# A change to a kernel

A Trainium2 kernel in raw Bass. Each change is traced through the code before it is run; then its result is given, and at the end why.

## The inputs

The reference program's inputs, by name, type and shape:

~~~text
L0_attn_x: float32 [4, 2048, 256]
L0_attn_w_qkv: float32 [768, 256]
L0_attn_w_out: float32 [256, 256]
L0_ffn_w_router: float32 [8, 256]
L0_ffn_w_gate: float32 [512, 256]
L0_ffn_w_down: float32 [8, 256, 512]
L0_c: float32 [4, 256]
L0_wmod: float32 [256, 1536]
~~~

## The kernel

This version passes the check below. Parts that the changes do not touch are left out, as marked.

~~~python
from contextlib import ExitStack
import concourse.bass as bass
from concourse import mybir
F32 = mybir.dt.float32
BF16 = mybir.dt.bfloat16
F32R = mybir.dt.float32r
I32 = mybir.dt.int32
ALU = mybir.AluOpType
ACT = mybir.ActivationFunctionType
AX_X = mybir.AxisListType.X
P = 128
D = 256
DC = D // P
H = 16
DH = D // H
HC = H // DC
VW = 32
SW = DH + 1
SPLIT = ((0, 0), (0, 1), (1, 0))
BATCH = 4
SEQ = 2048
TOK = BATCH * SEQ
TILES = TOK // P
GT = 4
GROUPS = TILES // GT
GW = GT * P
E = 8
F = 512
FC = F // P
CAP = 1280
SLOTS = E * CAP
ROW = D + 4 + 3 * BATCH
PARTS = 3
BW = 256
BS = CAP // BW
BIG = 1.0e5
LN_EPS = 1e-5
DEN_EPS = 1e-6
NR = 29
def adaln_block(nc, x, wqkv, wo, wr, wg, wd, c, wmod, out, xe, mod_rows):
    with ExitStack() as ctx:
        def sb(name, shape, dt=F32):
            return ctx.enter_context(nc.sbuf_tensor(name, shape, dt))
        def ps(name):
            return ctx.enter_context(nc.psum_tensor(name, [P, 512], F32))
        def sem(name):
            return ctx.enter_context(nc.semaphore(name))
        X = sb("X", [P, TILES, D])
        Sm = sb("Sm", [P, 2, H, P])
        QT = sb("QT", [P, 2, DC, GW])
        QS = sb("QS", [P, 2, 2, 2, DC, P], F32R)
        KS = sb("KS", [P, 2, 2, DC, P], F32R)
        KT = sb("KT", [P, 2, DC, GW])
        VA = sb("VA", [P, 2, GT, H, SW])
        hT = sb("hT", [P, 2, DC, GW], F32R)
        N1 = sb("N1", [P, GT, D])
        w_d_lo = sb("w_d_lo", [P, FC, D], F32R)
        Hrow = sb("Hrow", [P, 2, GT, ROW])
        h2T = sb("h2T", [P, DC, GW])
        EX = sb("EX", [P, 2, GW])
# ... lines 61 to 73 left out
        MB = sb("MB", [P, BATCH, 3, D])
# ... lines 75 to 79 left out
        ident = sb("ident", [P, P])
        tri = sb("tri", [P, P])
        before = sb("before", [P, P], BF16)
# ... lines 83 to 100 left out
        st2 = sb("st2", [P, GT, 6])
        mv2 = sb("mv2", [P, GT, 2])
        vp2 = sb("vp2", [P, GT])
        rs2 = sb("rs2", [P, GT])
        nm2 = sb("nm2", [P, GT])
        nb2 = sb("nb2", [P, GT])
# ... lines 107 to 149 left out
        WD = [[wq_flat[:, k * 1024:(k + 1) * 1024].rearrange("p (f n) -> p f n", f=FC) for k in range(2)],
# ... lines 151 to 153 left out
        XT = [a.rearrange("p (k c n) -> p k c n", k=2, c=DC)
# ... lines 155 to 157 left out
        GB = [EXf[:, i * 512:(i + 1) * 512] for i in range(2)]
        desti = [sb(f"desti{i}", [P, 2], I32) for i in range(2)]
        PJ = [ps("PJ0"), ps("PJ1")]
        SC = [ps("SC0"), ps("SC1")]
        OB = ps("OB")
        SB = ps("SB")
        MA = ps("MA")
        MD = ps("MD")
# ... lines 166 to 193 left out
        h_lo = sem("h_lo")
# ... lines 195 to 213 left out
        op_full = sem("op_full")
        og_done = sem("og_done")
        x1_done = sem("x1_done")
        bn2 = sem("bn2")
        ag2 = sem("ag2")
        vpe2 = sem("vpe2")
        pow2 = sem("pow2")
        rstd2 = sem("rstd2")
        n2_ready = sem("n2_ready")
        h2_scaled = sem("h2_scaled")
        h2_done = sem("h2_done")
        h2t_full = sem("h2t_full")
        h2t_done = sem("h2t_done")
        lg_full = sem("lg_full")
        taken = sem("taken")
        route = sem("route")
        gexp = sem("gexp")
        pos_full = sem("pos_full")
        breath = sem("breath")
        sent = [sem("sent0"), sem("sent1")]
        rows_in = [sem(f"rows_in{i}") for i in range(BS)]
        wd_in = [sem("wd_in0"), sem("wd_in1")]
# ... lines 236 to 252 left out
        N_CONST = 16 + BATCH + 1
        block = ctx.enter_context(nc.Block())
        def at_least(eng, s, n):
            if not (isinstance(n, int) and n <= 0):
                eng.wait_ge(s, n)
        def run_slots(eng, slot, early=None, early_at=1):
            for it in (-1, 0, 1):
                for j in range(8):
                    slot(it, j, it * 8 + j)
                    if early and it == -1 and j == early_at:
                        early()
            with eng.Fori(2, TILES // 8 - 1) as it:
                for j in range(8):
                    slot(it, j, 24 + j)
            for it in (TILES // 8 - 1, TILES // 8):
                for j in range(8):
                    slot(it, j, it * 8 + j)
            for j in range(2):
                slot(TILES // 8 + 1, j, TILES + 8 + j)
        def tile_ok(n):
            return 0 <= n < TILES
        def group_ok(n):
            return 0 <= n < GROUPS
        def halves(it, back):
            return (it - back) // 2 if isinstance(it, int) else (it - back) // 2
        def headslot(r):
            return [2 * r, 2 * r + 1]
        @block.sync
        def _(sp):
# ... lines 282 to 300 left out
            for k in range(2):
                sp.wait_ge(sent[k], 128 * (GROUPS // 2))
            sp.wait_ge(av_done, TILES)
            sp.wait_ge(route, NR * GROUPS)
            def load_rows(ep, s, n):
                S = ep * (2 * BS) + s
                if n >= BS:
                    sp.wait_ge(ys_done, 2 * (S - BS) + 2)
                sp.dma_start(Xr[s % BS],
                             xe[bass.ds(S * BW, BW), :].rearrange("(a p) r -> p a r", p=P)
                             ).then_inc(rows_in[s % BS], 16)
            def load_wd(ep, k, n):
                if n >= 1:
                    sp.wait_ge(wd_hi, ep * 2 + k - 1)
                    sp.wait_ge(wd_lo, ep * 2 + k - 1)
                sp.dma_start(WD_raw[k].rearrange("p f n -> p (f n)"),
                             wd[bass.ds((ep * 2 + k) * P, P), :]).then_inc(wd_in[k], 16)
            def expert_pair(ep, n):
                for s in range(2 * BS):
                    if s % BS == 0:
                        load_wd(ep, s // BS, n)
                    load_rows(ep, s, 10 * n + s)
# ... lines 323 to 326 left out
        def _(pool):
            pool.memset(bhot[:], 0.0).then_inc(fills, 1)
            pool.memset(partmask[:], 1.0).then_inc(fills, 1)
            pool.memset(erow[:], 0.0).then_inc(fills, 1)
            pool.memset(ident[:], 1.0).then_inc(fills, 1)
            pool.memset(tri[:], 1.0).then_inc(fills, 1)
            pool.memset(headmask[:], 1.0).then_inc(fills, 1)
# ... lines 334 to 375 left out
            def breather(k):
                pool.tensor_tensor(idle[:, k:k + 1], mhalf[:, 0:1], mhalf[:, 0:1], ALU.add).then_inc(breath, 1)
            def slot_(it, j, n):
                T = it * 8 + j
                G = it * 2 + j // 4
                gn, q, gp, tp = n // 4, j % 4, (j // 4) % 2, j % 2
                if tile_ok(n + 1):
                    q1, g1 = (q + 1) % 4, (gp if q < 3 else 1 - gp)
                    pool.wait_ge(k_hi, T + 2)
                    pool.tensor_tensor(KS[:, 1 - tp, 1], KT[:, g1, :, q1 * P:(q1 + 1) * P],
                                       KS[:, 1 - tp, 0].bitcast(F32), ALU.subtract).then_inc(k_lo, 1)
                leaving = q < 2 and group_ok(gn - 3)
                if leaving and q == 0:
                    pool.wait_ge(route, NR * (G - 3) + NR)
                    if gn == 3:
                        pool.wait_ge(init_out, 16)
                def modulate():
                    hp = 1 - gp
                    if gn == 1 and q == 2:
                        pool.wait_ge(mb_in, 32)
                    b = halves(it, 0 if gp == 1 else 1)
                    pool.wait_ge(n2_ready, 4 * (G - 1) + 2 * (q - 1))
                    breather(2 * q - 4)
                    for t in (2 * q - 4, 2 * q - 3):
                        pool.tensor_tensor(Hrow[:, hp, t, 0:D], Hrow[:, hp, t, 0:D],
                                           MB[:, bass.ds(b, 1), 2, :].rearrange("p a d -> p (a d)"),
                                           ALU.mult).then_inc(h2_scaled, 1)
                    pool.wait_ge(h2_scaled, 4 * (G - 1) + 2 * (q - 1))
                    breather(2 * q - 3)
                    for t in (2 * q - 4, 2 * q - 3):
                        pool.tensor_tensor(Hrow[:, hp, t, 0:D], Hrow[:, hp, t, 0:D],
                                           MB[:, bass.ds(b, 1), 1, :].rearrange("p a d -> p (a d)"),
                                           ALU.add).then_inc(h2_done, 1)
                if q == 3 and group_ok(gn - 1) and gn != GROUPS:
                    modulate()
                def send():
                    for t in (2 * q, 2 * q + 1):
                        for k in range(2):
                            pool.indirect_dma_start(
                                xe, bass.IndirectOffsetOnAxis(sloti[:, k, t:t + 1], 0), Hrow[:, 1 - gp, t, :], None,
                                bounds_check=SLOTS - 1, oob_is_err=False).then_inc(sent[1 - gp], 16)
                if leaving and q == 1 and gn != GROUPS:
                    send()
                if tile_ok(n - 1):
                    pool.wait_ge(og_done, T)
                    xt = X[:, bass.ds(T - 1, 1), :].rearrange("p a d -> p (a d)")
                    pool.tensor_tensor(xt, xt, og[:], ALU.add).then_inc(x1_done, 1)
                if q == 2 and group_ok(gn - 1) and gn != GROUPS:
                    modulate()
                def deviations(rs, vp, nm, nb, s_vp, s_pow, s_rstd, count):
                    pool.wait_ge(s_vp, count)
                    pool.tensor_tensor(rs[:], vp[:], mhalf[:], ALU.pow).then_inc(s_pow, 1)
                    pool.wait_ge(s_pow, count)
                    pool.tensor_tensor(nb[:], nm[:], rs[:], ALU.mult).then_inc(s_rstd, 1)
                if q == 1 and group_ok(gn + 2):
                    deviations(rs1, vp1, nm1, nb1, vpe1, pow1, rstd1, G + 3)
                if q == 1 and group_ok(gn - 1):
                    deviations(rs2, vp2, nm2, nb2, vpe2, pow2, rstd2, G)
                if q == 0 and group_ok(gn + 1):
                    for cidx in range(DC):
                        pool.wait_ge(h_hi, 2 * (G + 1) + cidx + 1)
                        pool.tensor_tensor(hT[:, 1, cidx, :], hT_raw[:, cidx, :], hT[:, 0, cidx, :].bitcast(F32),
                                           ALU.subtract).then_inc(h_lo, 1)
                if leaving and (q == 0 or gn == GROUPS):
                    send()
            pool.wait_ge(consts, N_CONST)
            run_slots(pool, slot_)
            def down_lo(ep, k):
                pool.wait_ge(wd_hi, ep * 2 + k + 1)
                pool.tensor_tensor(WD[k][1], WD_raw[k], WD[k][0].bitcast(F32), ALU.subtract).then_inc(wd_lo, 1)
            def give_back(ep, s, n):
                S = ep * (2 * BS) + s
                if s % BS == 2 and not (n >= 100 and s >= BS):
                    down_lo(*((ep, 1) if s < BS else (ep + 1, 0)))
                if s % BS == 0 and n >= 1:
                    pool.wait_ge(y_sent[0], 32 * (ep * BS + (s + 1) // 2))
                    pool.wait_ge(y_sent[1], 32 * (ep * BS + s // 2))
                pool.wait_ge(breath, 4 * (GROUPS - 1) + S)
                pool.wait_ge(ys_done, 2 * S + 2)
                breather(4)
                for a in range(2):
                    pool.indirect_dma_start(
                        out, bass.IndirectOffsetOnAxis(desti[s % 2][:, a:a + 1], 0), Ys[s % 2][:, a, :], None,
                        bounds_check=TOK - 1, oob_is_err=False, compute_op=ALU.add).then_inc(y_sent[s % 2], 16)
            down_lo(0, 0)
            pool.wait_ge(stored, 16 * GROUPS)
            for s in range(2 * BS):
                give_back(0, s, s)
# ... lines 464 to 471 left out
        def _(act):
# ... lines 473 to 483 left out
            act.activation(saca[:, 0:DC, :], MA[:, 0:DC * BATCH].rearrange("p (a b) -> p a b", a=DC),
                           ACT.Copy).then_inc(mod_ev, 1)
            act.activation(saca[:, DC:2 * DC, :],
                           MA[:, DC * BATCH:2 * DC * BATCH].rearrange("p (a b) -> p a b", a=DC),
                           ACT.Copy, bias=1.0).then_inc(mod_ev, 1)
            act.wait_ge(w_in, 64)
            for dst, src in ((w_qkv, w_qkv_raw), (w_o, w_o_raw)):
                act.activation(dst[:, 0], src, ACT.Copy).then_inc(w_hi, 1)
            def early():
                act.activation(w_g[:, 0], w_g_raw, ACT.Copy).then_inc(w_hi, 1)
            def stage1_transposed(it, G, cidx, bcol):
                N = G + 1
                act.wait_ge(pj_full, 8 * N + 2)
                act.activation(hT_raw[:, cidx, :], PJ[cidx][:], ACT.Identity,
                               scale=saca[:, DC + cidx, bass.ds(bcol, 1)],
                               bias=saca[:, cidx, bass.ds(bcol, 1)]).then_inc(h_raw, 1)
            def stage1_hi(G):
                N = G + 1
                for cidx in range(DC):
                    act.wait_ge(h_raw, 2 * N + cidx + 1)
                    act.activation(hT[:, 0, cidx, :], hT_raw[:, cidx, :], ACT.Copy).then_inc(h_hi, 1)
            def stage1_qk(G, m, npar, n_next):
                N = G + 1
                act.wait_ge(pj_full, 8 * N + m + 3)
                if n_next == 0 and m == 0:
                    act.wait_ge(gb_split, 8)
                if n_next >= 1 or m >= 2:
                    act.wait_ge(phi_done, 4 * N + m - 1)
                if n_next >= 2:
                    act.wait_ge(av_done, 4 * (N - 1))
                dst = QT if m < 2 else KT
                act.activation(EX[:, m % 2, :], PJ[m % 2][:], ACT.Exp)
                act.activation(dst[:, npar, m % 2, :], PJ[m % 2][:], ACT.Relu).then_inc(pj_read, 1)
            def normalise(dst, t, xt, rs, nb, s_ready):
                act.activation(dst, X[:, bass.ds(xt, 1), :].rearrange("p a d -> p (a d)"), ACT.Identity,
                               scale=rs[:, t:t + 1], bias=nb[:, t:t + 1]).then_inc(s_ready, 1)
            def ln2_norm(it, G, gn, gp):
                act.wait_ge(rstd2, G)
                if gn >= 3:
                    act.wait_ge(sent[1 - gp], 128 * ((it - 1) if gp == 0 else it))
                for t in range(GT):
                    normalise(Hrow[:, 1 - gp, t, 0:D], t, (G - 1) * GT + t, rs2, nb2, n2_ready)
            def ln1_norm(G, gl):
                L = G + 2
                act.wait_ge(rstd1, L + 1)
                if gl >= 1:
                    act.wait_ge(h_lo, 2 * L)
                for t in range(GT):
                    normalise(N1[:, t, :], t, L * GT + t, rs1, nb1, n1_ready)
            def take(dst, s_full, G):
                act.wait_ge(s_full, G - 1)
                act.activation(dst[:], MD[:, 0:GT * E].rearrange("p (t e) -> p t e", t=GT),
                               ACT.Copy).then_inc(taken, 1)
            def next_tile_hi(T, q, gp, tp, n):
                q1, g1 = (q + 1) % 4, (gp if q < 3 else 1 - gp)
                act.wait_ge(phi_done, (T + 1 - q1) + 4)
                if n >= 1:
                    act.wait_ge(sc_full, 4 * T)
                for odd in range(2):
                    act.activation(QS[:, 1 - tp, 0, odd], QT[:, g1, :, q1 * P:(q1 + 1) * P], ACT.Copy,
                                   scale=parity[:, odd:odd + 1]).then_inc(q_hi, 1)
                act.activation(KS[:, 1 - tp, 0], KT[:, g1, :, q1 * P:(q1 + 1) * P], ACT.Copy).then_inc(k_hi, 1)
            def stage1_v(G, u, npar, n_next):
                N = G + 1
                act.wait_ge(pj_full, 8 * N + u + 7)
                if n_next >= 2:
                    act.wait_ge(av_done, 4 * (N - 1))
                act.activation(VA[:, npar, 2 * u:2 * u + 2, :, 0:DH],
                               PJ[u][:].rearrange("p (t h e) -> p t h e", t=2, h=H),
                               ACT.Copy).then_inc(pj_read, 1)
            def slot_(it, j, n):
                T = it * 8 + j
                G = it * 2 + j // 4
# ... lines 557 to 562 left out
                if tile_ok(n - 1):
                    act.wait_ge(av_done, T)
                    at_least(act, on_full, T - 1)
                    act.activation(OTs[:].rearrange("p a i -> p (a i)"), OB[:], ACT.Copy).then_inc(ot_done, 1)
                if q == 1 and group_ok(gn - 2):
                    take(lg, lg_full, G)
                if tile_ok(n + 1):
                    next_tile_hi(T, q, gp, tp, n)
                if q == 0 and group_ok(gn - 2):
                    for cidx in range(DC):
                        act.wait_ge(h2t_full, 2 * (G - 2) + cidx + 1)
                        if gn >= 3:
                            act.wait_ge(lg_full, G - 2)
                        act.activation(h2T[:, cidx, :], PJ[cidx][:], ACT.Copy).then_inc(h2t_done, 1)
                if tile_ok(n):
                    act.wait_ge(knt_full, T + 1)
                    at_least(act, state_full, T - 1)
                    act.activation(Kn[:, tp, :], MA[:, 0:D], ACT.Copy).then_inc(kn_done, 1)
                if stage1:
                    if q == 0:
# ... lines 583 to 589 left out
                    elif q == 2:
                        stage1_qk(G, 2, npar, nx)
                    else:
                        stage1_v(G, 0, npar, nx)
                if tile_ok(n - 1):
                    act.wait_ge(at_full, T)
                    at_least(act, op_full, T - 1)
                    act.activation(ATs[:, 0].rearrange("p c i -> p (c i)"), MA[:, 0:D], ACT.Copy).then_inc(at_hi, 1)
                if q == 2 and group_ok(gn - 1):
                    ln2_norm(it, G, gn, gp)
                if q == 3 and group_ok(gn + 2):
                    ln1_norm(G, gn + 2)
                if stage1:
                    if q == 0:
                        stage1_hi(G)
                    elif q == 1:
                        stage1_qk(G, 1, npar, nx)
                    elif q == 2:
                        stage1_qk(G, 3, npar, nx)
                    elif q == 3:
                        stage1_v(G, 1, npar, nx)
                if q == 2 and group_ok(gn - 2):
                    g = G - 2
                    act.wait_ge(route, NR * g + 8)
                    act.activation(ee[:], lp[:], ACT.Exp).then_inc(gexp, 1)
                    act.activation(e12[:, 1, :], m2[:], ACT.Exp).then_inc(gexp, 1)
            act.wait_ge(dve_setup, 2)
            act.wait_ge(mod_ev, 2)
            run_slots(act, slot_, early, 4)
            def hidden(ep, s, n):
                S = ep * (2 * BS) + s
                for hh in range(2):
                    act.wait_ge(gate_full, 2 * S + hh + 1)
                    if n >= 2:
                        act.wait_ge(hid_lo, 2 * (S - 2) + hh + 1)
                        act.wait_ge(y_full, S - 1)
                    f = slice(2 * hh, 2 * hh + 2)
                    act.activation(hid_raw[s % 2][:, f, :], SC[hh][:].rearrange("p (f n) -> p f n", f=2),
                                   ACT.Silu).then_inc(silu_done, 1)
                    act.wait_ge(silu_done, 2 * S + hh + 1)
                    act.activation(hid[s % 2][0][:, f, :], hid_raw[s % 2][:, f, :], ACT.Copy).then_inc(hid_hi, 1)
            def slots_hi(ep, s, n):
                S = ep * (2 * BS) + s
                act.wait_ge(xt_full, S + 1)
                if n >= 2:
                    act.wait_ge(gate_full, 2 * (S - 1))
                act.activation(XT[s % 2][:, 0].rearrange("p c n -> p (c n)"), PJ[s % 2][:],
                               ACT.Copy).then_inc(xt_hi, 1)
            def down_hi(ep, k, n):
                act.wait_ge(wd_in[k], 16 * (ep + 1))
                if n >= 1:
                    act.wait_ge(y_full, (ep * 2 + k - 1) * BS)
                act.activation(WD[k][0], WD_raw[k], ACT.Copy).then_inc(wd_hi, 1)
            def batches(ep, s, n):
                S = ep * (2 * BS) + s
                act.wait_ge(xt_full, S + 1)
                if n >= 2:
                    act.wait_ge(gb_full, S - 1)
                act.activation(ohT[s % 2][:], OB[0:PARTS * BATCH, 0:BW], ACT.Copy).then_inc(oh_done, 1)
            def gates(ep, s, n):
                S = ep * (2 * BS) + s
                act.wait_ge(gb_full, S + 1)
                if n >= 2:
                    act.wait_ge(ys_done, 2 * (S - 1))
                act.activation(GB[s % 2], SB[:], ACT.Copy).then_inc(gb_done, 1)
            def step_b(ep, s, n, last):
                if not (last and s >= 2 * BS - 2):
                    slots_hi(*((ep, s + 2) if s + 2 < 2 * BS else (ep + 1, s + 2 - 2 * BS)), n + 2)
                    batches(*((ep, s + 2) if s + 2 < 2 * BS else (ep + 1, s + 2 - 2 * BS)), n + 2)
                if not (last and s == 2 * BS - 1):
                    e1, s1 = (ep, s + 1) if s + 1 < 2 * BS else (ep + 1, 0)
                    gates(e1, s1, n + 1)
                    hidden(e1, s1, n + 1)
                if s % BS == 1 and not (last and s >= BS):
                    down_hi(*((ep, 1, n // 10) if s < BS else (ep + 1, 0, 1)))
# ... lines 665 to 678 left out
        def _(dve):
# ... lines 680 to 702 left out
                def part(ins):
                    nonlocal m
                    m += 1
                    ins.then_inc(gb_split, 1)
                    dve.wait_ge(gb_split, m)
# ... lines 708 to 719 left out
            def masked_scores(T, r, tp, n):
                dve.wait_ge(sc_full, 4 * T + r + 1)
                if r == 0 and n >= 2:
                    dve.wait_ge(av_done, T - 1)
                o = Sm[:, tp].rearrange("p (c s) i -> p c s i", c=DC)[:, :, 2 * r:2 * r + 2, :]
                dve.tensor_tensor(o, SC[r % 2][:].rearrange("p (c s i) -> p c s i", c=2, s=2),
                                  tri[:].unsqueeze(1).unsqueeze(1).to_broadcast([P, 2, 2, P]),
                                  ALU.mult).then_inc(sm_done, 1)
            def normalise_heads(T, between):
                on = MD[:].rearrange("p (h w) -> p h w", h=H)
                dve.wait_ge(on_full, T)
                dve.tensor_scalar(den[:].unsqueeze(2), on[:, :, DH:DH + 1], DEN_EPS, None, ALU.max).then_inc(den_done, 1)
                between(False)
                dve.wait_ge(den_done, T)
                dve.reciprocal(rden[:], den[:]).then_inc(rden_done, 1)
                between()
                dve.wait_ge(rden_done, T)
                at_least(dve, at_full, T - 1)
                dve.tensor_tensor(An[:], on[:, :, 0:DH], rden[:].unsqueeze(2).to_broadcast([P, H, DH]),
                                  ALU.mult).then_inc(an_done, 1)
            def attention_lo(T):
                dve.wait_ge(at_hi, T)
                dve.tensor_tensor(ATs[:, 1].rearrange("p c i -> p (c i)"), MA[:, 0:D],
                                  ATs[:, 0].rearrange("p c i -> p (c i)").bitcast(F32),
                                  ALU.subtract).then_inc(at_lo, 1)
            def next_tile_lo(T, q, gp, tp, between):
                q1, g1 = (q + 1) % 4, (gp if q < 3 else 1 - gp)
                for odd in range(2):
                    dve.wait_ge(q_hi, 2 * (T + 1) + odd + 1)
                    dve.scalar_tensor_tensor(QS[:, 1 - tp, 1, odd], QT[:, g1, :, q1 * P:(q1 + 1) * P],
                                             parity[:, odd:odd + 1], QS[:, 1 - tp, 0, odd].bitcast(F32),
                                             ALU.mult, ALU.subtract).then_inc(q_lo, 1)
                    between()
            def state(it, T, j):
                keep_it = carry[:].rearrange("p a b -> p (a b)")[:, bass.ds(it, 1)] if j == 7 else 1.0
                dve.wait_ge(state_full, T + 1)
                dve.scalar_tensor_tensor(Sbd[:, :, 0:SW], SB[:, 0:H * SW].rearrange("p (h w) -> p h w", h=H),
                                         keep_it, headmask[:], ALU.mult, ALU.mult).then_inc(sbd_done, 1)
            def phi(G, m, npar):
                N = G + 1
                dst = (QT if m < 2 else KT)[:, npar, m % 2, :]
                dve.wait_ge(pj_read, 6 * N + m + 1)
                dve.scalar_tensor_tensor(dst, dst, 1.0, EX[:, m % 2, :], ALU.add, ALU.min).then_inc(phi_done, 1)
            def ln_tail(st, mv, vp, nm, s_ag, s_vp, count):
                for t in range(GT):
                    dve.bn_aggr(mv[:, t, :], st[:, t, :]).then_inc(s_ag, 1)
                dve.wait_ge(s_ag, 4 * count)
                dve.tensor_scalar(nm[:].unsqueeze(2), mv[:, :, 0:1], -1.0, None, ALU.mult)
                dve.tensor_scalar(vp[:].unsqueeze(2), mv[:, :, 1:2], LN_EPS, None, ALU.add).then_inc(s_vp, 1)
            def ln1_stats(it, G, gp):
                L = G + 2
                xi = it + 2 if not isinstance(it, int) else it + 2
                dve.wait_ge(x_in[gp], 16 * xi)
                for t in range(GT):
                    dve.bn_stats(st1[:, t, :], X[:, bass.ds(L * GT + t, 1), :].rearrange("p a d -> p (a d)")
                                 ).then_inc(bn1, 1)
            revb = rev[:].unsqueeze(1).to_broadcast([P, GT, E])
            def wide(a):
                return a.unsqueeze(2).to_broadcast([P, GT, E])
            def done(ins):
                ins.then_inc(route, 1)
            def choose(g, k):
                if k == 0:
                    dve.wait_ge(taken, 2 * g + 1)
                else:
                    dve.wait_ge(route, NR * g + k)
                if k == 0:
                    done(dve.tensor_reduce(lmax[:], lg[:], AX_X, ALU.max))
                elif k == 1:
                    done(dve.tensor_tensor(lp[:], lg[:], wide(lmax[:]), ALU.subtract))
                elif k == 2:
                    done(dve.tensor_scalar(lp[:], lp[:], -104.0, None, ALU.max))
                elif k == 3:
                    done(dve.scalar_tensor_tensor(cand[:], lp[:], 0.0, revb, ALU.is_equal, ALU.mult))
                elif k == 4:
                    done(dve.tensor_reduce(rk[:, 0, :], cand[:], AX_X, ALU.max))
                elif k == 5:
                    done(dve.tensor_tensor(oh[:, 0], revb, wide(rk[:, 0, :]), ALU.is_equal))
                elif k == 6:
                    done(dve.scalar_tensor_tensor(lp2[:], oh[:, 0], -1.0e30, lp[:], ALU.mult, ALU.add))
                elif k == 7:
                    done(dve.tensor_reduce(m2[:], lp2[:], AX_X, ALU.max))
                elif k == 8:
                    done(dve.tensor_tensor(cand[:], lp2[:], wide(m2[:]), ALU.is_equal))
                elif k == 9:
                    done(dve.tensor_tensor(cand[:], cand[:], revb, ALU.mult))
                elif k == 10:
                    done(dve.tensor_reduce(rk[:, 1, :], cand[:], AX_X, ALU.max))
                elif k == 11:
                    done(dve.tensor_tensor(oh[:, 1], revb, wide(rk[:, 1, :]), ALU.is_equal))
                elif k == 12:
                    done(dve.tensor_tensor(mask[:], oh[:, 0], oh[:, 1], ALU.add))
            def place(it, g, pg, gn, k):
# ... lines 813 to 833 left out
                elif k == 4:
                    if gn >= 3:
                        dve.wait_ge(sent[1 - pg], 128 * ((it - 1) if pg == 0 else it))
                    done(dve.tensor_copy(sloti[:], slot[:]))
                    done(dve.scalar_tensor_tensor(gk[:], slot[:], BIG / 2, gk[:], ALU.is_lt, ALU.mult))
# ... lines 839 to 844 left out
                elif k == 8:
                    row = Hrow[:, pg].rearrange("p t r -> p r t")
                    done(dve.tensor_tensor(row[:, D:D + 2, :], gk[:],
                                           esum[:].unsqueeze(1).to_broadcast([P, 2, GT]), ALU.mult))
            def place_ids(it, pg):
                row = Hrow[:, pg].rearrange("p t r -> p r t")
                dve.tensor_scalar(row[:, D + 3:D + 4, :], rk[:, 0:1, :], -1.0, float(E), ALU.mult, ALU.add)
                dve.tensor_copy(row[:, D + 2:D + 3, :], tokf[:].unsqueeze(1))
                dve.tensor_copy(row[:, D + 4:ROW, :],
                                bhot[:, bass.ds(halves(it, 1), 1), :].rearrange("p a k -> p k a")
                                .to_broadcast([P, PARTS * BATCH, GT]))
            def slot_(it, j, n):
                T = it * 8 + j
                G = it * 2 + j // 4
                gn, q, gp = n // 4, j % 4, (j // 4) % 2
                npar = 1 - gp
                tp = j % 2
                stage1 = group_ok(gn + 1)
                small = [0]
                def between(from_q1=True):
                    if q == 1 and not from_q1:
                        return
                    k = small[0]
                    small[0] += 1
                    if group_ok(gn - 2):
                        if q == 1 and k < 13:
                            choose(G - 2, k)
                        if q == 3 and k < 9:
                            place(it, G - 2, gp, gn, k)
                if n == 1:
                    dve.wait_ge(mb_in, 32)
                if tile_ok(n):
                    masked_scores(T, 0, tp, n)
                    masked_scores(T, 1, tp, n)
                if q == 3 and group_ok(gn - 2):
                    place_ids(it, gp)
                between(False)
                if tile_ok(n - 1):
                    normalise_heads(T, between)
                between()
                if tile_ok(n + 1):
                    next_tile_lo(T, q, gp, tp, between)
                if tile_ok(n):
                    masked_scores(T, 2, tp, n)
                    between()
# ... lines 890 to 900 left out
                if tile_ok(n - 1):
                    b = halves(it, 0 if j >= 1 else 1)
                    dve.wait_ge(op_full, T)
                    at_least(dve, x1_done, T - 1)
                    dve.tensor_tensor(og[:], MD[:, 0:D], MB[:, bass.ds(b, 1), 0, :].rearrange("p a d -> p (a d)"),
                                      ALU.mult).then_inc(og_done, 1)
                between()
                if tile_ok(n - 2):
                    dve.wait_ge(x1_done, T - 1)
                    dve.bn_stats(st2[:, (j - 2) % 4, :], X[:, bass.ds(T - 2, 1), :].rearrange("p a d -> p (a d)")
                                 ).then_inc(bn2, 1)
                between()
                if q == 0:
                    if group_ok(gn + 2):
                        ln1_stats(it, G, gp)
                if q == 1:
                    if group_ok(gn - 1):
                        dve.wait_ge(bn2, 4 * G)
                    if group_ok(gn + 2):
                        dve.wait_ge(bn1, 4 * (G + 3))
                    if stage1:
                        phi(G, 1, npar)
                    if group_ok(gn + 2):
                        ln_tail(st1, mv1, vp1, nm1, ag1, vpe1, G + 3)
                    if group_ok(gn - 1):
                        ln_tail(st2, mv2, vp2, nm2, ag2, vpe2, G)
                if q == 2 and stage1:
                    phi(G, 3, npar)
                if q == 2 and gn == GROUPS:
                    for t in range(GT):
                        row = Hrow[:, 1 - gp, t, 0:D]
                        dve.wait_ge(n2_ready, 4 * (G - 1) + t + 1)
                        dve.tensor_tensor(row, row, MB[:, BATCH - 1, 2, :], ALU.mult).then_inc(h2_scaled, 1)
                        dve.wait_ge(h2_scaled, 4 * (G - 1) + t + 1)
                        dve.tensor_tensor(row, row, MB[:, BATCH - 1, 1, :], ALU.add).then_inc(h2_done, 1)
                while small[0] < 13:
                    between()
                if q == 0 and group_ok(gn - 3):
                    dve.tensor_scalar(tokf[:], tokf[:], float(GW), None, ALU.add).then_inc(dve_setup, 1)
            run_slots(dve, slot_, early)
            def slots_lo(S, par):
                dve.wait_ge(xt_hi, S + 1)
                dve.tensor_tensor(XT[par][:, 1].rearrange("p c n -> p (c n)"), PJ[par][:],
                                  XT[par][:, 0].rearrange("p c n -> p (c n)").bitcast(F32),
                                  ALU.subtract).then_inc(xt_lo, 1)
            def hidden_lo(S, par):
                for hh in range(2):
                    f = slice(2 * hh, 2 * hh + 2)
                    dve.wait_ge(hid_hi, 2 * S + hh + 1)
                    dve.tensor_tensor(hid[par][1][:, f, :], hid_raw[par][:, f, :],
                                      hid[par][0][:, f, :].bitcast(F32), ALU.subtract).then_inc(hid_lo, 1)
            def slot_meta(ep, s, n):
# ... lines 953 to 957 left out
                dve.wait_ge(rows_in[s % BS], 16 * (ep * 2 + s // BS + 1))
                dve.tensor_scalar(first, row[:, :, D + 3:D + 4], eno, None, ALU.is_equal).then_inc(meta, 1)
                if n >= 2:
                    dve.wait_ge(y_sent[par], 32 * (ep * BS + s // 2))
                dve.tensor_copy(desti[par][:].unsqueeze(2), row[:, :, D + 2:D + 3]).then_inc(meta, 1)
                dve.wait_ge(meta, 5 * S + 1)
                dve.tensor_scalar(other, first, -1.0, 1.0, ALU.mult, ALU.add).then_inc(meta, 1)
                dve.tensor_tensor(wa, row[:, :, D:D + 1], first, ALU.mult)
                dve.wait_ge(meta, 5 * S + 3)
                dve.tensor_tensor(wb, row[:, :, D + 1:D + 2], other, ALU.mult).then_inc(meta, 1)
                dve.wait_ge(meta, 5 * S + 4)
                dve.tensor_tensor(w, wa, wb, ALU.add).then_inc(meta, 1)
            def weighted_rows(ep, s):
                S, par = ep * (2 * BS) + s, s % 2
                dve.wait_ge(gb_done, S + 1)
                dve.wait_ge(y_full, S + 1)
                dve.wait_ge(meta, 5 * S + 5)
                for a in range(2):
                    dve.scalar_tensor_tensor(Ys[par][:, a, :], (MA, MD)[par][:, a * D:(a + 1) * D],
                                             bs[par][:, 8 + a:9 + a], GB[par][:, a * D:(a + 1) * D],
                                             ALU.mult, ALU.mult).then_inc(ys_done, 1)
            def step_b(ep, s, n, last):
                if not (last and s + 2 >= 2 * BS):
                    slots_lo(ep * (2 * BS) + s + 2, s % 2)
                slot_meta(ep, s, n)
                if not (last and s + 1 >= 2 * BS):
                    hidden_lo(ep * (2 * BS) + s + 1, (s + 1) % 2)
                weighted_rows(ep, s)
# ... lines 986 to 996 left out
        def _(pe):
# ... lines 998 to 1025 left out
            def head_rows(T, q):
                pe.wait_ge(ot_done, T)
                at_least(pe, og_done, T - 1)
                for i in range(4):
                    last = pe.transpose(MD[:, i * P:(i + 1) * P], OTs[:, i, :], ident[:])
                last.then_inc(on_full, 1)
            def key_rows(T, q, gp):
                at_least(pe, at_lo, T - 1)
                for cc in range(DC):
                    last = pe.transpose(MA[:, cc * P:(cc + 1) * P], KT[:, gp, cc, q * P:(q + 1) * P], ident[:])
                last.then_inc(knt_full, 1)
            def from_state(T, q, gp):
                at_least(pe, ot_done, T)
                at_least(pe, sbd_done, T)
                for i in range(4):
                    mm(OB[:, i * P:(i + 1) * P], Sbd[:, 4 * i:4 * i + 4, :].rearrange("p h w -> p (h w)"),
                       QT[:, gp, i // 2, q * P:(q + 1) * P], start=(i == 0), stop=False, skip_group_check=True)
            def from_tile(T, q, gp, tp, part):
                pe.wait_ge(sm_done, 4 * T + 2 + 2 * part)
                for i in (part, part + 2):
                    for a in range(4):
                        h = 4 * i + a
                        last = mm(OB[32 * a:32 * a + SW, i * P:(i + 1) * P], VA[:, gp, q, h, :], Sm[:, tp, h, :],
                                  start=False, stop=(part == 1), skip_group_check=True)
                if part == 1:
                    last.then_inc(av_done, 1)
            def add_to_state(T, q, gp, tp, j):
                pe.wait_ge(kn_done, T + 1)
                both = SB[:, 0:H * SW]
                if j == 0:
                    mm(both.rearrange("p (h w) -> p h w", h=H), ident[:], Sbd[:, :, 0:SW], start=True, stop=False,
                       skip_group_check=True)
                for cc in range(DC):
                    last = mm(SB[:, cc * HC * SW:(cc + 1) * HC * SW].rearrange("p (h w) -> p h w", h=HC),
                              Kn[:, tp, cc * P:(cc + 1) * P], VA[:, gp, q, cc * HC:(cc + 1) * HC, 0:SW],
                              start=False, stop=True, skip_group_check=True)
                last.then_inc(state_full, 1)
            def attention_columns(T, n):
                pe.wait_ge(an_done, T)
                if tile_ok(n):
                    pe.wait_ge(kn_done, T + 1)
                else:
                    pe.wait_ge(at_lo, T - 1)
                a = An[:].rearrange("p h e -> p (h e)")
                for cc in range(DC):
                    last = pe.transpose(MA[:, cc * P:(cc + 1) * P], a[:, cc * P:(cc + 1) * P], ident[:])
                last.then_inc(at_full, 1)
            def out_product(T):
                pe.wait_ge(at_lo, T)
                for cc in range(DC):
                    for i, (ap, wp) in enumerate(SPLIT):
                        last = mm(MD[:, 0:D], ATs[:, ap, cc, :], w_o[:, wp, cc, :], start=(cc + i == 0),
                                  stop=(cc == DC - 1 and i == len(SPLIT) - 1))
                last.then_inc(op_full, 1)
            def stage1_transposes(G, gn):
                N = G + 1
                pe.wait_ge(n1_ready, 4 * N + 4)
                at_least(pe, pj_read, 6 * N)
                if group_ok(gn - 2):
                    pe.wait_ge(h2t_done, 2 * (G - 2) + 2)
                for cc in range(DC):
                    for t in range(GT):
                        last = pe.transpose(PJ[cc][:, t * P:(t + 1) * P], N1[:, t, cc * P:(cc + 1) * P], ident[:])
                    last.then_inc(pj_full, 1)
            def stage1_qk(G, m):
                N = G + 1
                if isinstance(G, int) and N == 0 and m == 0:
                    pe.wait_ge(w_lo, 2)
                if m == 0:
                    pe.wait_ge(h_raw, 2 * N + 2)
                    pe.wait_ge(h_lo, 2 * N + 2)
                elif m >= 2:
                    pe.wait_ge(pj_read, 6 * N + m - 1)
                for cc in range(DC):
                    for i, (hp, wp) in enumerate(SPLIT):
                        last = mm(PJ[m % 2][:], w_qkv[:, wp, cc, m * P:(m + 1) * P], hT[:, hp, cc, :],
                                  start=(cc + i == 0), stop=(cc == DC - 1 and i == len(SPLIT) - 1))
                last.then_inc(pj_full, 1)
            def stage1_v(G, u):
                N = G + 1
                pe.wait_ge(pj_read, 6 * N + 3 + u)
                for t in range(2):
                    for cc in range(DC):
                        for i, (hp, wp) in enumerate(SPLIT):
                            last = mm(PJ[u][:, t * D:(t + 1) * D],
                                      hT[:, hp, cc, (2 * u + t) * P:(2 * u + t + 1) * P],
                                      w_qkv[:, wp, cc, 2 * D:3 * D], start=(cc + i == 0),
                                      stop=(cc == DC - 1 and i == len(SPLIT) - 1))
                last.then_inc(pj_full, 1)
            def h2_transposes(G, gn, hp):
                pe.wait_ge(h2_done, 4 * (G - 1))
                if group_ok(gn):
                    pe.wait_ge(pj_read, 6 * G + 6)
                else:
                    pe.wait_ge(h2t_done, 2 * (G - 2))
                for cc in range(DC):
                    for t in range(GT):
                        last = pe.transpose(PJ[cc][:, t * P:(t + 1) * P], Hrow[:, hp, t, cc * P:(cc + 1) * P],
                                            ident[:])
                    last.then_inc(h2t_full, 1)
            def logits_free(G, T, n):
                g = G - 2
                pe.wait_ge(h2t_done, 2 * g + 2)
                pe.wait_ge(og_done, T - 1 if tile_ok(n - 2) else TILES)
                if n // 4 - 2 >= 1:
                    pe.wait_ge(route, NR * g)
            def logits_of(t):
                for cc in range(DC):
                    last = mm(MD[:, t * E:(t + 1) * E], h2T[:, cc, t * P:(t + 1) * P], w_r[:, cc, :],
                              start=(cc == 0), stop=(cc == DC - 1))
                if t == GT - 1:
                    last.then_inc(lg_full, 1)
            def positions(G, T, n):
                g = G - 2
                pe.wait_ge(route, NR * g + 13)
                at_least(pe, og_done, T if tile_ok(n - 1) else TILES)
                all_ = MD[:, 0:GT * E].rearrange("p (t e) -> p t e", t=GT)
                mm(all_, before[:], mask[:], start=True, stop=True, skip_group_check=True)
                for t in range(GT - 1):
                    mm(all_[:, t + 1:GT, :], ones[:], mask[:, t:t + 1, :].to_broadcast([P, GT - 1 - t, E]),
                       start=False, stop=True, skip_group_check=True)
                mm(all_, ones[:], macc[:].unsqueeze(1).to_broadcast([P, GT, E]), start=False, stop=True,
                   skip_group_check=True).then_inc(pos_full, 1)
            def slot_(it, j, n):
                T = it * 8 + j
                G = it * 2 + j // 4
# ... lines 1152 to 1209 left out
            run_slots(pe, slot_)
            pe.wait_ge(route, NR * GROUPS)
            pe.wait_ge(w_lo, 3)
            pe.wait_ge(gb_split, 8)
# ... lines 1214 to 1261 left out
            def step_b(ep, s, n, last):
                for ahead, part in ((2, slot_columns), (1, gate)):
                    if not (last and s + ahead >= 2 * BS):
                        part(*((ep, s + ahead) if s + ahead < 2 * BS else (ep + 1, s + ahead - 2 * BS)), n + ahead)
                down(ep, s, n)
# ... lines 1267 to 1276 left out
def kernel(L0_attn_x, L0_attn_w_qkv, L0_attn_w_out, L0_ffn_w_router, L0_ffn_w_gate, L0_ffn_w_down, L0_c, L0_wmod):
# ... lines 1278 to 1280 left out
    def chunked(a):
        a = np.asarray(a)
        return np.ascontiguousarray(a.reshape(DC, P, -1).transpose(1, 0, 2))
# ... lines 1284 to 1295 left out
    ins = [nc.dram_tensor(k, a.shape, F32, kind="ExternalInput").ap() for k, a in arrays.items()]
    out = nc.dram_tensor("out", (TOK, D), F32, kind="ExternalOutput").ap()
    xe = nc.dram_tensor("slot_rows", (SLOTS, ROW), F32, kind="Internal").ap()
    mod_rows = nc.dram_tensor("mod_rows", (BATCH, 3 * D), F32, kind="Internal").ap()
# ... lines 1300 to 1303 left out
~~~

## The check

Each version is built for the chip and then run in the instruction-level simulator with its race detector on. The run must end, and the outputs must be finite and agree with the reference within bounds. A version can fail by a data race, a semaphore race, a deadlock, NaN or inf, wrong values, a read of memory that it has not written, or a refusal by the build. The simulator fills memory that was never written with NaN and refuses most reads of bytes that still belong to an earlier tile.

## Change 1, to the kernel above

~~~diff
--- before.py
+++ after.py
@@ -220,6 +220,7 @@
         pow2 = sem("pow2")
         rstd2 = sem("rstd2")
         n2_ready = sem("n2_ready")
+        last_rows = sem("last_rows")
         h2_scaled = sem("h2_scaled")
         h2_done = sem("h2_done")
         h2t_full = sem("h2t_full")
@@ -387,6 +388,8 @@
                 leaving = q < 2 and group_ok(gn - 3)
                 if leaving and q == 0:
                     pool.wait_ge(route, NR * (G - 3) + NR)
+                    if gn - 3 == GROUPS - 1:
+                        pool.wait_ge(last_rows, 1)
                     if gn == 3:
                         pool.wait_ge(init_out, 16)
                 def modulate():
@@ -408,14 +411,14 @@
                                            ALU.add).then_inc(h2_done, 1)
                 if q == 3 and group_ok(gn - 1) and gn != GROUPS:
                     modulate()
-                def send():
-                    for t in (2 * q, 2 * q + 1):
+                def send(half):
+                    for t in (2 * half, 2 * half + 1):
                         for k in range(2):
                             pool.indirect_dma_start(
                                 xe, bass.IndirectOffsetOnAxis(sloti[:, k, t:t + 1], 0), Hrow[:, 1 - gp, t, :], None,
                                 bounds_check=SLOTS - 1, oob_is_err=False).then_inc(sent[1 - gp], 16)
                 if leaving and q == 1 and gn != GROUPS:
-                    send()
+                    send(1)
                 if tile_ok(n - 1):
                     pool.wait_ge(og_done, T)
                     xt = X[:, bass.ds(T - 1, 1), :].rearrange("p a d -> p (a d)")
@@ -436,8 +439,11 @@
                         pool.wait_ge(h_hi, 2 * (G + 1) + cidx + 1)
                         pool.tensor_tensor(hT[:, 1, cidx, :], hT_raw[:, cidx, :], hT[:, 0, cidx, :].bitcast(F32),
                                            ALU.subtract).then_inc(h_lo, 1)
-                if leaving and (q == 0 or gn == GROUPS):
-                    send()
+                if leaving and q == 0 and gn != GROUPS:
+                    send(0)
+                if leaving and q == 1 and gn == GROUPS:
+                    send(0)
+                    send(1)
             pool.wait_ge(consts, N_CONST)
             run_slots(pool, slot_)
             def down_lo(ep, k):
@@ -519,10 +525,12 @@
                                scale=rs[:, t:t + 1], bias=nb[:, t:t + 1]).then_inc(s_ready, 1)
             def ln2_norm(it, G, gn, gp):
                 act.wait_ge(rstd2, G)
-                if gn >= 3:
+                if gn == GROUPS:
+                    act.wait_ge(h_lo, 2 * GROUPS)
+                elif gn >= 3:
                     act.wait_ge(sent[1 - gp], 128 * ((it - 1) if gp == 0 else it))
                 for t in range(GT):
-                    normalise(Hrow[:, 1 - gp, t, 0:D], t, (G - 1) * GT + t, rs2, nb2, n2_ready)
+                    normalise(N1[:, t, :] if gn == GROUPS else Hrow[:, 1 - gp, t, 0:D], t, (G - 1) * GT + t, rs2, nb2, n2_ready)
             def ln1_norm(G, gl):
                 L = G + 2
                 act.wait_ge(rstd1, L + 1)
@@ -608,6 +616,10 @@
                         stage1_qk(G, 3, npar, nx)
                     elif q == 3:
                         stage1_v(G, 1, npar, nx)
+                if q == 3 and gn == GROUPS:
+                    act.wait_ge(h2_done, 4 * GROUPS)
+                    act.wait_ge(sent[1 - gp], 128 * (GROUPS // 2 - 1))
+                    act.activation(Hrow[:, 1 - gp, :, 0:D], N1[:], ACT.Copy).then_inc(last_rows, 1)
                 if q == 2 and group_ok(gn - 2):
                     g = G - 2
                     act.wait_ge(route, NR * g + 8)
@@ -867,6 +879,9 @@
                     k = small[0]
                     small[0] += 1
                     if group_ok(gn - 2):
+                        if q == 1 and k == 0 and gn == GROUPS:
+                            dve.wait_ge(bn2, 4 * G)
+                            ln_tail(st2, mv2, vp2, nm2, ag2, vpe2, G)
                         if q == 1 and k < 13:
                             choose(G - 2, k)
                         if q == 3 and k < 9:
@@ -877,6 +892,8 @@
                     masked_scores(T, 0, tp, n)
                     masked_scores(T, 1, tp, n)
                 if q == 3 and group_ok(gn - 2):
+                    if gn == GROUPS + 1:
+                        dve.wait_ge(last_rows, 1)
                     place_ids(it, gp)
                 between(False)
                 if tile_ok(n - 1):
@@ -914,7 +931,7 @@
                     if group_ok(gn + 2):
                         ln1_stats(it, G, gp)
                 if q == 1:
-                    if group_ok(gn - 1):
+                    if group_ok(gn - 1) and gn != GROUPS:
                         dve.wait_ge(bn2, 4 * G)
                     if group_ok(gn + 2):
                         dve.wait_ge(bn1, 4 * (G + 3))
@@ -922,13 +939,13 @@
                         phi(G, 1, npar)
                     if group_ok(gn + 2):
                         ln_tail(st1, mv1, vp1, nm1, ag1, vpe1, G + 3)
-                    if group_ok(gn - 1):
+                    if group_ok(gn - 1) and gn != GROUPS:
                         ln_tail(st2, mv2, vp2, nm2, ag2, vpe2, G)
                 if q == 2 and stage1:
                     phi(G, 3, npar)
                 if q == 2 and gn == GROUPS:
                     for t in range(GT):
-                        row = Hrow[:, 1 - gp, t, 0:D]
+                        row = N1[:, t, :]
                         dve.wait_ge(n2_ready, 4 * (G - 1) + t + 1)
                         dve.tensor_tensor(row, row, MB[:, BATCH - 1, 2, :], ALU.mult).then_inc(h2_scaled, 1)
                         dve.wait_ge(h2_scaled, 4 * (G - 1) + t + 1)
@@ -1120,8 +1137,8 @@
                     pe.wait_ge(h2t_done, 2 * (G - 2))
                 for cc in range(DC):
                     for t in range(GT):
-                        last = pe.transpose(PJ[cc][:, t * P:(t + 1) * P], Hrow[:, hp, t, cc * P:(cc + 1) * P],
-                                            ident[:])
+                        row = N1[:, t, :] if gn == GROUPS + 1 else Hrow[:, hp, t, 0:D]
+                        last = pe.transpose(PJ[cc][:, t * P:(t + 1) * P], row[:, cc * P:(cc + 1) * P], ident[:])
                     last.then_inc(h2t_full, 1)
             def logits_free(G, T, n):
                 g = G - 2
~~~

### Trace

1. The diff, hunk by hunk.
- New semaphore `last_rows`.
- Pool, `leaving and q == 0`: an added wait on `last_rows` when `gn - 3 == GROUPS - 1`.
- Pool `send` takes a `half`. For `gn == GROUPS` both halves go out at the end of q = 1.
- ACT `ln2_norm`: for `gn == GROUPS` it waits on `h_lo` instead of `sent`, and writes N1 instead of Hrow.
- ACT at q = 3, `gn == GROUPS`: waits on `h2_done` and `sent`, copies N1 to Hrow, increments `last_rows`.
- DVE `between`: for `gn == GROUPS`, q = 1, k = 0, a `bn2` wait and the `ln_tail` on st2, mv2, vp2, nm2.
- DVE before `place_ids`: a wait on `last_rows` at `gn == GROUPS + 1`.
- DVE q = 1 tail: the old `bn2` wait and `ln_tail` are dropped for `gn == GROUPS`.
- DVE q = 2, `gn == GROUPS`: the modulation rows come from N1.
- PE `h2_transposes`: N1 as source at `gn == GROUPS + 1`.

2. Index ranges. TILES = 64 and GROUPS = 16. `run_slots` runs n from -8 to 73. Inside `Fori` the Python n is 24 + j, so gn is 6 or 7 and no new branch is emitted there. The new branches fall in the unrolled trips: it = 8 gives gn = 16 (n = 64..67) and gn = 17 (n = 68..71); it = 9 gives gn = 18 (n = 72, 73). Early and middle trips (gn = 6: q = 0 `send(0)`, q = 1 `send(1)`) issue the same DMAs in the same places as before.

3. `last_rows`: can its waits be met, and only by one increment? The sole increment is the ACT copy at n = 67. The Pool wait is at gn = 18, q = 0, and the DVE wait is at n = 71. Both come later and both want 1, so nothing ambiguous appears.

4. Sends at gn = 16. Group 13 lies in `Hrow[:, 1]` (gp = 0). Both halves move to n = 65, after Pool's `deviations(rs2, ...)`, which has `pool.wait_ge(s_vp, count)` with `vpe2` at 16. Group 13's `sent[1]` total becomes 7 x 128 = 896. The consumers are the ACT copy, `128 * (GROUPS // 2 - 1)` = 896, and `place` k = 4 at n = 67, 128 x (8 - 1) = 896. The counts agree. However, the sends now depend on DVE delivering the `vpe2` increment at n = 65, which step 7 examines.

5. N1 as a target at gn = 16. Is an earlier reader of N1 still running? N1's last rows are group 15's, read by `stage1_transposes`. `act.wait_ge(h_lo, 2 * GROUPS)` asks for 32. Pool reaches it at gn = 14 with `h_hi` at 2 * 15 + 2 = 32, and that follows `h_raw`, itself behind `pj_full` of those transposes. The old bytes are therefore free.

6. The later use of N1. DVE at n = 66 waits `n2_ready` 60 + t + 1 before touching row t, and raises `h2_done` to 64. ACT at n = 67 waits 64 and then copies. PE for group 15 waits `4 * (G - 1)` = 64 with G = 17. PE and ACT both only read N1 there. `Hrow[:, 1, :, 0:D]` is overwritten only after 896 in `sent[1]`, so group 13's DMA reads are complete. The DVE `place_ids` write to `Hrow[:, 1]` at n = 71 is ordered by `last_rows`. Shapes match, [128, 4, 256] fp32 on both sides of an SBUF-to-SBUF `activation` Copy, which ScalarE can do.

7. The moved `ln_tail`. Where in program order does k = 0 fall at n = 65? DVE's `slot_` at n = 65 has it = 8, j = 1, G = 16, gn = 16, q = 1, `small = [0]`:
- `tile_ok(65)` is false, so there are no `masked_scores`.
- q is not 3, so there is no `place_ids`.
- `between(False)` returns at `if q == 1 and not from_q1`, leaving `small[0]` at 0.
- `tile_ok(n - 1)` is `tile_ok(64)`, false, so `normalise_heads` is skipped.
- The next line is a plain `between()`: k = 0, `group_ok(14)` true, q = 1, gn = 16. It emits `dve.wait_ge(bn2, 4 * G)` with 4 * 16 = 64.

8. What is `bn2` at that point? The increment printed is `dve.bn_stats(st2[:, (j - 2) % 4, :], ...).then_inc(bn2, 1)` under `if tile_ok(n - 2)`. The first is n = 2 (tile 0). A middle trip such as n = 26 does tile 24. n = 64 does tile 62, after which `bn2` is 63. The 64th is tile 63, at n = 65. In the slot body that block stands after the `og` block and after several `between()` calls, hence after the wait of step 7. The wait and the only remaining increment sit on the same DVE stream, with the wait first.

9. Could another increment make up the difference? Lines 890 to 900 of this slot are left out, but they too come after that first `between()`, and the same stream could not reach them. The old code is a check on the count: it placed `dve.wait_ge(bn2, 4 * G)` after the `bn_stats` of the same slot, where 4G is exactly reached. `st2` is also DVE's own work, and no printed line on another engine increments `bn2`. The semaphore stays at 63.

10. Does the wait hold up the rest? The Trainium skill's architecture page gives each engine its own instruction stream, synchronised only through semaphores, so DVE's stream stops at an unmet `wait_ge`. `vpe2` stays at 15. Pool stops in `deviations(rs2, ...)` at n = 65 before `send(0)`. ACT stops at `act.wait_ge(rstd2, G)` for 16, at n = 66. Group 14's `choose` never starts, so `route` stops, and SP's `sp.wait_ge(route, NR * GROUPS)` and PE's equivalent wait are never met. Nothing times out of the wait by itself.

11. Could a different failure be met earlier? Before n = 65 the only altered behaviour is the absence of `send(0)` at n = 64, which merely delays a DMA. The Pool and ACT work ahead of the stall is unchanged. The parts left out (the rest of `slot_`, `scores`, `kernel`) cannot be checked, but none of them runs on DVE between n = 64 and the blocking wait apart from lines already in the passing version.

12. Weighing. The N1 staging, the `sent` counts and `last_rows` hold up. The `bn2` wait of 64 placed ahead of the 64th `bn_stats` on the same in-order stream blocks on every schedule. The forecast is a deadlock with DVE waiting on `bn2` at 63 in slot 65, and Pool, ACT, PE and SP queued behind it.

Verdict before the run: it deadlocks (chance of passing: 3 in 100).

### Result

The version deadlocked.

~~~text
DeadlockException: Deadlock detected!
simulate(): machine quiescent with 19 timeline(s) still parked — deadlock:
  core 0 I-130: parked on SemWait { wait: SyncWait { sync_type: semaphore, id: 169, ant_name: Some("sent0"), wait_mode: sem_ge_imm, wait_value: Some(1024), wait_reg: None }, receive_overhead_ns: 0 }
  core 0 I-2682: parked on SemWait { wait: SyncWait { sync_type: semaphore, id: 156, ant_name: Some("rstd2"), wait_mode: sem_ge_imm, wait_value: Some(16), wait_reg: None }, receive_overhead_ns: 4 }
  core 0 I-5450: parked on SemWait { wait: SyncWait { sync_type: semaphore, id: 152, ant_name: Some("bn2"), wait_mode: sem_ge_imm, wait_value: Some(64), wait_reg: None }, receive_overhead_ns: 7 }
[cut]
~~~

## Trying a fix

Steps 7 to 9 found it: I-5450, parked on `bn2` at 64, is DVE's moved wait in slot 65; I-2682 on `rstd2` 16 and I-130 on `sent0` 1024 follow. The list is cut. Moving tile 63's `bn_stats` ahead keeps the early `ln_tail`.

~~~diff
--- before.py
+++ after.py
@@ -881,4 +881,7 @@
                     if group_ok(gn - 2):
                         if q == 1 and k == 0 and gn == GROUPS:
+                            dve.wait_ge(x1_done, T - 1)
+                            dve.bn_stats(st2[:, (j - 2) % 4, :], X[:, bass.ds(T - 2, 1), :].rearrange("p a d -> p (a d)")
+                                         ).then_inc(bn2, 1)
                             dve.wait_ge(bn2, 4 * G)
                             ln_tail(st2, mv2, vp2, nm2, ag2, vpe2, G)
@@ -923,5 +926,5 @@
                                       ALU.mult).then_inc(og_done, 1)
                 between()
-                if tile_ok(n - 2):
+                if tile_ok(n - 2) and n != TILES + 1:
                     dve.wait_ge(x1_done, T - 1)
                     dve.bn_stats(st2[:, (j - 2) % 4, :], X[:, bass.ds(T - 2, 1), :].rearrange("p a d -> p (a d)")
~~~

Pool raises `x1_done` to 64 in slot 64, from `og_done` of the same slot, so the early `bn_stats` can run and brings `bn2` to 64 before the wait. Skipping the regular one in slot 65 keeps the total at 64. The `x1_done` wait also puts `ln_tail` after Pool's last reads of `vp2` and `nm2`. What remains is the untested N1 staging and the late sends of group 13, whose printed counts agree. Chance of passing: 87 in 100.

The patched version passed the check.

The pass confirms that 64 increments of `bn2` are reached before the moved wait, and that no second fault was hidden in the simulator; the patched version was not run on a chip. The patch cures the fault and keeps the early `ln_tail`. Against the kernel above, it gives up letting group 14's `choose` start before `x1_done` 64; change 1 had already put its `bn2` wait ahead of that `choose`. Holding `choose` back and placing the wait and `ln_tail` behind the regular `bn_stats` should also serve. No run tested the N1 staging alone.

## Why change 1 failed

The rule is that of an in-order queue: an engine that stops at an unmet wait never reaches its own later instructions, so the increments that the wait counts must be issued before it or come from another engine. It comes from the separate instruction streams that step 10 names. Before the change, the wait stood in the q = 1 tail, behind the `bn_stats` of its own slot.

A chip would hang too: the Trainium skill's page on debugging hangs lists unsatisfiable semaphore waits as a cause (not run).

The trace in hindsight. The forecast was right, and steps 7 and 8 decided it. One detail of step 4 is false: it says that both halves of group 13 move to n = 65, but in the kernel above the second half already went out at the end of n = 65, after `deviations(rs2, ...)`, by `if leaving and (q == 0 or gn == GROUPS):`; only the first half moves, which does not touch the verdict. Steps 9 and 11 lean on left-out lines. The result settles the `bn2` doubt. The pass of the patched version, which keeps the N1 staging and `last_rows`, supports steps 3, 5 and 6 and the counts of step 4, in the simulator only.

To carry over. When a wait and the work behind it move earlier within a loop slot, count the increments that the same engine has issued before the new place; a wait whose final increment comes later on its own in-order stream can never be met.
